# A change to a kernel

A Trainium2 kernel in raw Bass for eight cores. Each change is traced through the code before it is run; then its result is given, and at the end why.

## The inputs

From the reference program:

~~~python
kernel_name = 'mk_adaln_d1_jaxref_2048_075c8a'
~~~

The reference program's inputs, by name, type and shape, before any split over the cores:

~~~text
L0_attn_x: float32 [4, 2048, 2048]
L0_attn_wq: float32 [2048, 2048]
L0_attn_wk: float32 [2048, 2048]
L0_attn_wv: float32 [2048, 2048]
L0_attn_wo: float32 [2048, 2048]
L0_ffn_w1: float32 [8192, 2048]
L0_ffn_w2: float32 [8192, 2048]
L0_ffn_w3: float32 [2048, 8192]
L0_c: float32 [4, 2048]
L0_wmod: float32 [2048, 12288]
~~~

## The kernel

This version passes the check below. Parts that the changes do not touch are left out, as marked.

~~~python
import math
from contextlib import ExitStack
import numpy as np
import concourse.bass as bass
import concourse.mybir as mybir
from concourse.bass_utils import run_bass_kernel_spmd
F32 = mybir.dt.float32
BF16 = mybir.dt.bfloat16
AF = mybir.ActivationFunctionType
ALU = mybir.AluOpType
AX = mybir.AxisListType
B, T, D, NH, HD = 4, 2048, 2048, 16, 128
DFF = 8192
NKC = D // 128
NFC = DFF // 128
OWN = 1024
NTT = OWN // 128
SCALE_S = 1.0 / math.sqrt(HD)
MAGIC = 12582912.0
MODV = (2, 4, 3, 5)
TWO_PI = 2.0 * math.pi
CW1 = float(np.float32(TWO_PI))
CW2 = float(np.float32(np.float64(TWO_PI) - np.float64(np.float32(TWO_PI))))
CW3 = float(np.float64(TWO_PI) - np.float64(np.float32(TWO_PI)) - np.float64(CW2))
R2PI = float(np.float32(1.0 / TWO_PI))
PI_HALF = float(np.float32(math.pi / 2))
PI_HALF_LO = float(np.float64(math.pi / 2) - np.float64(np.float32(math.pi / 2)))
PI_F = float(np.float32(math.pi))
NU = NH * NTT
def unit_items(u):
    h, i = u // 8, u % 8
    if h < 12:
        g = h // 4 + 1
        p = [("K", h + 1, t) for t in range(4)] + [("Q", h + 1, t) for t in range(2)]
        p += [("V", g, 4 * (h % 4) + t) for t in range(4)]
        place = {0: (0, 1), 1: (2, "a"), 2: (3, "m0"), 3: (4, "a"),
                 4: (5, 6), 5: (7, "a"), 6: (8, "m1"), 7: (9, "a")}[i]
    elif h < 15:
        p = [("K", h + 1, t) for t in range(4)] + [("Q", h + 1, t) for t in range(2)]
        place = {0: (0, None), 1: (1, "a"), 2: (2, "m0"), 3: (None, "a"),
                 4: (3, None), 5: (4, "a"), 6: (5, "m1"), 7: (None, "a")}[i]
    else:
        p = []
        place = {0: (None, None), 1: (None, "a"), 2: ("m0", None), 3: (None, "a"),
                 4: (None, None), 5: (None, "a"), 6: ("m1", None), 7: (None, "a")}[i]
    out = []
    for w in place:
        if w is None or (w == "a" and u < 3):
            out.append(None)
        elif w == "a":
            out.append(("AV", (u - 3) // 2, 0))
        elif w == "m0" or w == "m1":
            out.append(("M", 2 * h + (w == "m1"), 0))
        else:
            out.append(p[w])
    return out
ITEMS = []
for tg in range(4):
    ITEMS.append(("K", 0, tg))
    if tg < 2:
        ITEMS.append(("Q", 0, tg))
    ITEMS += [("V", 0, 4 * tg + t) for t in range(4)]
for u in range(NU):
    ITEMS += [it for it in unit_items(u) if it]
ITEMS.append(("AV", 63, 0))
INDEX = {it: n for n, it in enumerate(ITEMS)}
FREED = []
for n, it in enumerate(ITEMS):
    FREED.append(n // 2 + 1)
DONE = {it: n + 1 for it, n in INDEX.items()}
ROPE_ORDER = [n for n, it in enumerate(ITEMS) if it[0] in "KQ"]
ROPED = {ITEMS[n]: m for m, n in enumerate(ROPE_ORDER)}
PIECES = [("k", 0), ("q", 0)]
for h in range(NH):
    if h < 15:
        PIECES += [("k", h + 1), ("q", h + 1)]
    PIECES += [("m", 4 * h + j) for j in range(4)]
PIECE = {pc: n for n, pc in enumerate(PIECES)}
def piece_item(n):
    kind, i = PIECES[n]
    return {"k": ("K", i, 3), "q": ("Q", i, 1), "m": ("M", i // 2, 0)}[kind]
def piece_done(n):
    return DONE[piece_item(n)]
UNIT_OF = {it: u for u in range(NU) for it in unit_items(u) if it}
PIECES_AT = {u: [n for n in range(5, len(PIECES))
                 if UNIT_OF.get(piece_item(n - 5), -1) + 1 == u] for u in range(NU)}
ABS_AT = [range(9 * u // 4, min(256, 9 * (u + 1) // 4)) for u in range(NU)]
ON_DVE = [n % 9 in (1, 4, 7) for n in range(256)]
ABS_CNT = [sum(1 for m in range(n + 1) if ON_DVE[m] == ON_DVE[n]) for n in range(256)]
NABS_D = sum(ON_DVE)
NABS = 256 - NABS_D
def build(nc):
    x_d = nc.dram_tensor("x", [T, D], F32, kind="ExternalInput").ap()
    cvec_d = nc.dram_tensor("cvec", [128, NKC], F32, kind="ExternalInput").ap()
    pos_d = nc.dram_tensor("pos", [1, T], F32, kind="ExternalInput").ap()
    wmc_d = nc.dram_tensor("wmc", [8, 128, NKC, 512], F32, kind="ExternalInput").ap()
    wmr_d = nc.dram_tensor("wmr", [D, 4 * D], F32, kind="ExternalInput").ap()
    wq_d = nc.dram_tensor("wq", [NH, 128, NKC, 128], F32, kind="ExternalInput").ap()
    wk_d = nc.dram_tensor("wk", [NH, 128, NKC, 128], F32, kind="ExternalInput").ap()
    wv_d = nc.dram_tensor("wv", [4, 128, NKC, 512], F32, kind="ExternalInput").ap()
    wo_d = nc.dram_tensor("wo", [4, 128, NKC, 512], F32, kind="ExternalInput").ap()
    w1_d = nc.dram_tensor("w1", [NFC, 128, NKC * 128], F32, kind="ExternalInput").ap()
    w2_d = nc.dram_tensor("w2", [NFC, 128, NKC * 128], F32, kind="ExternalInput").ap()
    w3_d = nc.dram_tensor("w3", [4 * 16, 128, 4 * 512], F32, kind="ExternalInput").ap()
    out_d = nc.dram_tensor("out", [OWN, D], F32, kind="ExternalOutput").ap()
    y_d = nc.dram_tensor("yspill", [NH, 128, OWN], BF16, kind="Internal").ap()
    x2_d = nc.dram_tensor("x2spill", [OWN, D], F32, kind="Internal").ap()
    row_d = nc.dram_tensor("modrow", [4, D], F32, kind="Internal").ap()
# ... lines 109 to 112 left out
    base = (nc.sbuf_base + 31) & ~31
    def sb(name, shape, dtype, kb):
        return nc.alloc_sbuf_tensor_at(name, shape, dtype, offset=base + int(kb * 1024)).ap()
    idf = sb("idf", [128, 128], F32, 0)
# ... lines 117 to 127 left out
    nm = sb("nm", [128, 8], F32, 4.28125)
    lsum = sb("lsum", [128, 8], F32, 4.3125)
# ... lines 130 to 142 left out
    pex = sb("pex", [128, 2 * 2048], BF16, 149)
# ... lines 144 to 191 left out
    PA = nc.alloc_psum_tensor("PA", [128, 2048], F32).ap()
    PB = nc.alloc_psum_tensor("PB", [128, 1024], F32).ap()
    PC = nc.alloc_psum_tensor("PC", [128, 1024], F32).ap()
    stack = ExitStack()
    def sem(name):
        return stack.enter_context(nc.semaphore(name))
    def sems(name, n):
        return [sem("%s%d" % (name, i)) for i in range(n)]
# ... lines 200 to 209 left out
    p_rot, p_kq, v_abs = sem("p_rot"), sem("p_kq"), sem("v_abs")
    v_max, v_bias, v_gate = sem("v_max"), sem("v_bias"), sem("v_gate")
    v_rec, v_norm, v_tc, v_row = sem("v_rec"), sem("v_norm"), sem("v_tc"), sem("v_row")
# ... lines 213 to 219 left out
    a_rope, a_silu, a_std, a_ln, a_exp = (
        sem("a_rope"), sem("a_silu"), sem("a_std"), sem("a_ln"), sem("a_exp"))
# ... lines 222 to 225 left out
    pe_mod, pe_ln, pe_g, pe_s, pe_t = (
        sem("pe_mod"), sem("pe_ln"), sem("pe_g"), sem("pe_s"), sem("pe_t"))
# ... lines 228 to 230 left out
    def part(t, i, n):
        return t[:, i * n:(i + 1) * n]
    G = [part(PC, 0, 512), part(PC, 1, 512)]
    TB = [part(PB, 0, 512).bitcast(BF16), part(PB, 1, 512).bitcast(BF16)]
    LNB = [part(PA, i, 512).bitcast(BF16) for i in range(4)] + TB
# ... lines 236 to 240 left out
    ACC = [part(PA, i, 512) for i in range(4)] + [part(PB, i, 512) for i in range(2)] + G
# ... lines 242 to 245 left out
    LAST_PROJ = DONE[("Q", 15, 1)]
    mxt, amx, ainv, s3, dd, ms, rs3, m3 = [part(tok8, i, 8) for i in range(8)]
    def freed_for(items):
        need = [0, 0]
        for it in items:
            n = INDEX[it]
            need[n % 2] = max(need[n % 2], FREED[n])
        return need
    def chunk(n):
        return flat[n // 128][(n % 128) * 131072:(n % 128 + 1) * 131072].rearrange(
            "(p n) -> p n", p=128)
    def ring_of(tau, hf):
        if tau >= 128:
            return 380 + 2 * (tau - 128) + hf
        return 3 * tau + hf - 4 if tau >= 2 else tau
    def weights(tau, hf):
        return part(wld0, 2 * tau + hf, 1024) if tau < 2 else part(wld, ring_of(tau, hf) % 4, 1024)
    RING = [(tau, 2) for tau in range(2)]
    RING += [(tau, hf) for tau in range(2, 128) for hf in range(3)]
    RING += [(tau, hf) for tau in range(128, 192) for hf in range(2)]
    def sync_program(e):
# ... lines 267 to 281 left out
        def load_abs(n):
            e.dma_start(out=part(absr, n % 4, 1024), in_=chunk(n)).then_inc(abs_ld[n % 4], 16)
# ... lines 284 to 287 left out
        for u in range(NU):
            for n in ABS_AT[u]:
                if n + 4 < 256:
                    e.wait_ge(v_abs if ON_DVE[n] else a_abs, ABS_CNT[n])
                    load_abs(n + 4)
            p = (u - 4) // 2
# ... lines 294 to 304 left out
            if u == 122:
                e.wait_ge(v_norm, 121)
                e.wait_ge(row_st, 64 * 3)
                e.dma_start(out=gab[:, :],
                            in_=row_d[0:1, :].broadcast_to((128, D))).then_inc(ga_ld, 16)
            if u in (118, 120, 124):
# ... lines 311 to 314 left out
                e.dma_start(out=ysb[:, h0 * OWN:h1 * OWN].rearrange("p (h t) -> p h t", h=h1 - h0),
                            in_=y_d[h0:h1, :, :].rearrange("h p t -> p h t")).then_inc(y_ld, 16)
        e.wait_ge(pe_g, DONE[("AV", 63, 0)])
        e.dma_start(out=part(xres, 0, 2048), in_=x_d[0:128, :]).then_inc(xr_ld[0], 16)
        e.wait_ge(a_abs, NABS)
# ... lines 320 to 338 left out
        def slot_free(n):
            m = n - 4
            if m < 0:
                e.wait_ge(v_h2, 2 * NTT)
            elif RING[m][1] == 2:
                e.wait_ge(a_abs, NABS + RING[m][0] + 1)
            else:
                e.wait_ge(v_t, 2 * RING[m][0] + RING[m][1] + 1)
        def load_tile(tau):
            src = (w1_d, w2_d)[tau % 2][tau // 2] if tau < 128 else w3_d[tau - 128]
            for hf in range(2 if tau >= 2 else 0):
                n = ring_of(tau, hf)
                slot_free(n)
                e.dma_start(out=part(wld, n % 4, 1024),
                            in_=part(src, hf, 1024)).then_inc(w_ld[n % 4], 16)
            if tau < 128:
                n = ring_of(tau, 2)
                slot_free(n)
                e.dma_start(out=part(wld, n % 4, 1024),
                            in_=chunk(256 + tau)).then_inc(w_ld[n % 4], 16)
        for tau in range(128):
            load_tile(tau)
        def load_x2(m):
            dgq, tt = m // 8, m % 8
            e.dma_start(out=xo[tt][:, :],
                        in_=x2_d[tt * 128:(tt + 1) * 128, dgq * 512:(dgq + 1) * 512]).then_inc(
                x2_ld[tt], 16)
        def store_out(m):
            dgq, tt = m // 8, m % 8
            e.wait_ge(v_out, m + 1)
            e.dma_start(out=out_d[tt * 128:(tt + 1) * 128, dgq * 512:(dgq + 1) * 512],
                        in_=xo[tt][:, :]).then_inc(out_st[tt], 16)
# ... lines 371 to 392 left out
    def gpsimd_program(e):
        def load_mod(m):
            if m >= 4:
                e.wait_ge(pe_mod, m - 3)
            e.dma_start(out=part(mring, m % 4, NKC * 512),
                        in_=wmc_d[m].rearrange("p k n -> p (k n)")).then_inc(mod_ld[m % 4], 16)
        def load_piece(n):
            kind, i = PIECES[n]
            if n >= 5:
                e.wait_ge(pe_g, piece_done(n - 5))
            if kind == "m":
                v, kc = MODV[i // 16] - 2, i % 16
                src = wmr_d[kc * 128:(kc + 1) * 128, v * D:(v + 1) * D]
            else:
                src = (wk_d if kind == "k" else wq_d)[i].rearrange("p k n -> p (k n)")
            e.dma_start(out=part(wrg, n % 5, 2048), in_=src).then_inc(wr_ld[n % 5], 16)
        def load_wv(g, q):
            if g:
                e.wait_ge(pe_g, DONE[("V", g - 1, 15)])
            e.dma_start(out=part(wvb, q, 2048),
                        in_=wv_d[g][:, 4 * q:4 * q + 4, :].rearrange("p k n -> p (k n)")).then_inc(
                wv_ld[q], 16)
        def load_wo(c, q):
            e.dma_start(out=part(wob[c], q, 2048),
                        in_=wo_d[c][:, 4 * q:4 * q + 4, :].rearrange("p k n -> p (k n)")).then_inc(
                wo_ld[c], 16)
        def rotate(kind, h, t):
# ... lines 420 to 425 left out
            if m:
                e.wait_ge(p_kq, m)
            e.tensor_tensor(out=rt2[0:32, :], in0=src[32:64, :], in1=sinT[32:64, cs],
                            op=ALU.mult).then_inc(p_rot)
# ... lines 430 to 436 left out
            e.tensor_tensor(out=dst[0:64, cs], in0=src[0:64, :], in1=rt2[:, :],
                            op=ALU.add).then_inc(p_kq)
        for m in range(7):
            load_mod(m)
# ... lines 441 to 451 left out
        for u in range(NU):
# ... lines 453 to 458 left out
            if 98 <= u < 114 and u % 2 == 0:
                e.wait_ge(pe_g, DONE[("AV", 47, 0)])
                load_wo((u - 98) // 8, (u - 98) // 2 % 4)
            elif 118 <= u < 126:
# ... lines 463 to 470 left out
        for f in range(NFC):
# ... lines 472 to 474 left out
            e.tensor_tensor(out=sqacc[:, :], in0=sqacc[:, :], in1=ubuf[:, :],
                            op=ALU.add).then_inc(p_sq)
    def vector_program(e):
        e.memset(cst[:, 0:1], 1e-5)
# ... lines 479 to 494 left out
        for q in range(4):
# ... lines 496 to 501 left out
            e.tensor_scalar(out=rn[:, :], in0=ra[:, :], scalar1=R2PI, scalar2=MAGIC,
                            op0=ALU.mult, op1=ALU.add).then_inc(v_rope)
            e.wait_ge(v_rope, n + 2)
            e.tensor_scalar_add(out=rn[:, :], in0=rn[:, :], scalar1=-MAGIC).then_inc(v_rope)
# ... lines 506 to 508 left out
            e.scalar_tensor_tensor(out=rr[:, :], in0=rn[:, :], scalar=-CW1, in1=ra[:, :],
                                   op0=ALU.mult, op1=ALU.add).then_inc(v_rope)
            for i, cw in enumerate((CW2, CW3)):
                e.wait_ge(v_rope, n + 4 + i)
                e.scalar_tensor_tensor(out=rr[:, :], in0=rn[:, :], scalar=-cw, in1=rr[:, :],
                                       op0=ALU.mult, op1=ALU.add).then_inc(v_rope)
            e.wait_ge(v_rope, n + 6)
            if tb == 0:
# ... lines 517 to 519 left out
            else:
                e.tensor_scalar(out=ra[:, :], in0=rr[:, :], scalar1=-PI_F, scalar2=CW1,
                                op0=ALU.is_lt, op1=ALU.mult).then_inc(v_rope)
                e.wait_ge(v_rope, n + 7)
                e.tensor_tensor(out=rr[:, :], in0=rr[:, :], in1=ra[:, :], op=ALU.add).then_inc(v_rope)
            e.wait_ge(v_rope, n + 8)
            e.tensor_scalar(out=ra[:, :], in0=rr[:, :], scalar1=PI_F, scalar2=-CW1,
                            op0=ALU.is_gt, op1=ALU.mult).then_inc(v_rope)
            e.wait_ge(v_rope, n + 9)
            e.tensor_tensor(out=rr[:, :], in0=rr[:, :], in1=ra[:, :], op=ALU.add).then_inc(v_rope)
            e.wait_ge(v_rope, n + 10)
            e.tensor_scalar(out=rr[:, :], in0=rr[:, :], scalar1=-PI_F, scalar2=PI_F,
                            op0=ALU.max, op1=ALU.min).then_inc(v_rope)
        def ln_evict(m):
            tg, kp = m // 8, m % 8
            e.wait_ge(pe_ln, m + 1)
            for kc in (2 * kp, 2 * kp + 1):
                e.tensor_scalar(out=h_sb[:, kc * T + tg * 512:kc * T + (tg + 1) * 512],
                                in0=part(LNB[m % 6], kc % 2, 512), scalar1=modc[:, kc:kc + 1],
                                scalar2=modc[:, 16 + kc:17 + kc], op0=ALU.mult,
                                op1=ALU.add).then_inc(v_ln)
        def ln_stats(t):
            q = t % 4
            if t >= 4 and t % 2 == 0:
                e.wait_ge(v_ag, t - 2)
            e.wait_ge(x_ld[q], 16 * (t // 4 + 1))
            for c in range(4):
                i = e.bn_stats(out=st4[:, q * 24 + c * 6:q * 24 + (c + 1) * 6],
                               in_=xrg[:, q * 2048 + c * 512:q * 2048 + (c + 1) * 512])
            i.then_inc(v_bn)
        def ln_means(p):
            if p >= 2:
                e.wait_ge(v_rs, 2 * p - 2)
                e.wait_ge(a_std, p - 1)
            e.wait_ge(v_bn, 2 * p + 2)
            for q in (2 * p % 4, 2 * p % 4 + 1):
                e.bn_aggr(out=mv4[:, 2 * q:2 * q + 2], in_=part(st4, q, 24)).then_inc(v_ag)
        def ln_scales(p):
            q = 2 * p % 4
            e.wait_ge(a_std, p + 1)
            if p >= 2:
                e.wait_ge(v_xh, 2 * p - 2)
            e.reciprocal(out=ln4[:, 4 + q:6 + q], in_=ln4[:, q:q + 2]).then_inc(v_rs)
            e.wait_ge(v_rs, 2 * p + 1)
            e.scalar_tensor_tensor(out=ln4[:, 8 + q:10 + q],
                                   in0=mv4.rearrange("p (q t) -> p q t", t=2)[:, q:q + 2, 0],
                                   scalar=-1.0, in1=ln4[:, 4 + q:6 + q], op0=ALU.mult,
                                   op1=ALU.mult).then_inc(v_rs)
            e.wait_ge(v_rs, 2 * p + 2)
        def ln_apply(t):
            q = t % 4
            if t >= 6:
                e.wait_ge(pe_ln, 8 * ((t - 6) // 4 + 1))
            e.tensor_scalar(out=xh[t % 6], in0=part(xrg, q, 2048), scalar1=ln4[:, 4 + q:5 + q],
                            scalar2=ln4[:, 8 + q:9 + q], op0=ALU.mult, op1=ALU.add).then_inc(v_xh)
        def ln_pair(p):
            ln_stats(2 * p)
            ln_stats(2 * p + 1)
            ln_means(p)
            ln_scales(p)
            ln_apply(2 * p)
            ln_apply(2 * p + 1)
# ... lines 582 to 584 left out
        e.tensor_reduce(out=modc[:, :], in_=G[0][:, 0:64].rearrange("p (n t) -> p n t", t=2),
                        axis=AX.X, op=ALU.add).then_inc(v_ca)
        e.wait_ge(v_ca, 1)
        e.tensor_scalar_add(out=modc[:, 0:16], in0=modc[:, 0:16], scalar1=1.0).then_inc(v_ca)
# ... lines 589 to 597 left out
        def add_row(i):
# ... lines 599 to 607 left out
            e.tensor_tensor(out=modacc[:, :], in0=G[n % 2], in1=modacc[:, :],
                            op=ALU.add).then_inc(g_free[n % 2])
            if i % 8 == 7:
                e.wait_ge(g_free[n % 2], FREED[n])
                if v == 0 or v == 3:
                    ng = 4 if v else 0
                    e.tensor_scalar(out=modt[:, :], in0=modacc[:, :], scalar1=0.0, scalar2=2.0,
                                    op0=ALU.is_ge, op1=ALU.mult).then_inc(v_gate)
                    e.wait_ge(v_gate, ng + 1)
                    e.tensor_scalar_add(out=modt[:, :], in0=modt[:, :], scalar1=-1.0).then_inc(v_gate)
                    e.wait_ge(v_gate, ng + 2)
                    e.tensor_tensor(out=modacc[:, :], in0=modacc[:, :], in1=modt[:, :],
                                    op=ALU.mult).then_inc(v_gate)
                    e.wait_ge(v_gate, ng + 3)
                    e.tensor_scalar_max(out=modacc[:, :], in0=modacc[:, :],
                                        scalar1=0.25).then_inc(v_gate)
                    e.wait_ge(v_gate, ng + 4)
                    e.tensor_tensor(out=modacc[:, :], in0=modacc[:, :], in1=modt[:, :],
                                    op=ALU.mult).then_inc(v_row)
                else:
                    e.tensor_scalar_add(out=modacc[:, :], in0=modacc[:, :],
                                        scalar1=1.0 if v == 1 else 0.0).then_inc(v_row)
        def unit_evict(it):
            if it and it[0] == "M":
                add_row(it[1])
        def copy_t(u):
            for hf in range(2):
                e.wait_ge(pe_t, 2 * u + hf + 1)
                e.tensor_copy(out=ptr4[:, 8 * hf:8 * hf + 8, u % 4 * 128:(u % 4 + 1) * 128],
                              in_=TB[hf].rearrange("p (k s) -> p k s", k=8)).then_inc(v_tc)
        def abs_sum(n):
            e.wait_ge(abs_ld[n % 4], 16 * (n // 4 + 1))
            e.tensor_reduce(out=accw[:, n:n + 1], in_=part(absr, n % 4, 1024), axis=AX.X,
                            op=ALU.add, apply_absolute_value=True).then_inc(v_abs)
        for u in range(NU):
            e.wait_ge(pe_s, u + 1)
            e.tensor_reduce(out=nm[:, u % 4:u % 4 + 1], in_=PA[:, :], axis=AX.X, op=ALU.max,
                            negate=True).then_inc(v_max)
            e.wait_ge(v_max, u + 1)
            e.tensor_scalar_mul(out=nm[:, 4 + u % 4:5 + u % 4], in0=nm[:, u % 4:u % 4 + 1],
                                scalar1=SCALE_S).then_inc(v_bias)
            if u:
                unit_evict(unit_items(u - 1)[1])
            if u:
                copy_t(u - 1)
            e.wait_ge(a_exp, u + 1)
            e.reciprocal(out=lsum[:, 4 + u % 4:5 + u % 4],
                         in_=lsum[:, u % 4:u % 4 + 1]).then_inc(v_rec)
            e.wait_ge(v_rec, u + 1)
            e.tensor_scalar_mul(out=part(pex, u % 2, 2048), in0=part(pex, u % 2, 2048),
                                scalar1=lsum[:, 4 + u % 4:5 + u % 4]).then_inc(v_norm)
            unit_evict(unit_items(u)[0])
            for n in ABS_AT[u]:
                if ON_DVE[n]:
                    abs_sum(n)
        copy_t(NU - 1)
        e.wait_ge(a_abs, NABS)
        e.wait_ge(v_abs, NABS_D)
        e.tensor_reduce(out=wss[:, 0:2], in_=accw[:, 0:256].rearrange("p (w n) -> p w n", w=2),
                        axis=AX.X, op=ALU.add).then_inc(v_ws)
        def residual(tt, c):
            xt = part(xres, tt % 2, 2048)
            if c == 0:
                e.wait_ge(xr_ld[tt % 2], 16 * (tt // 2 + 1))
            e.wait_ge(pe_wo, 4 * tt + 2 * c + 2)
            if tt or c:
                e.wait_ge(v_x2, 2 * tt + c)
            e.tensor_tensor(out=atmp[:, :], in0=part(PA, c, 1024), in1=part(gab, c, 1024),
                            op=ALU.mult).then_inc(v_ev)
            e.wait_ge(v_ev, 2 * tt + c + 1)
            e.tensor_tensor(out=part(xt, c, 1024), in0=part(xt, c, 1024), in1=atmp[:, :],
                            op=ALU.add).then_inc(v_x2)
        def modulate(tt):
            h2 = h2b[tt % 2][:, :]
            if tt == 0:
                e.wait_ge(cs_ld, 32)
            if tt >= 2:
                e.wait_ge(a_qs, tt - 1)
            e.wait_ge(a_mean, tt + 1)
            e.scalar_tensor_tensor(out=h2, in0=part(xres, tt % 2, 2048), scalar=mv[:, 0:1],
                                   in1=cbb[:, :], op0=ALU.add, op1=ALU.mult).then_inc(v_h2)
            e.wait_ge(a_std2, tt + 1)
            e.reciprocal(out=mv[:, 3:4], in_=mv[:, 2:3]).then_inc(v_rs2)
            e.wait_ge(v_rs2, tt + 1)
            e.wait_ge(v_h2, 2 * tt + 1)
            e.scalar_tensor_tensor(out=h2, in0=h2, scalar=mv[:, 3:4], in1=sbb[:, :],
                                   op0=ALU.mult, op1=ALU.add).then_inc(v_h2)
            e.wait_ge(v_h2, 2 * tt + 2)
            if tt:
                e.wait_ge(v_tk, 6 * tt)
            e.tensor_reduce(out=tk[:, 1:2], in_=h2, axis=AX.X, op=ALU.max,
                            apply_absolute_value=True).then_inc(v_mx2)
        def token_scale(tt):
            n = 6 * tt
            if tt == 0:
                e.wait_ge(pe_ws, 1)
                e.tensor_scalar(out=wsm[:, 0:2], in0=G[0][:, 0:2], scalar1=1.0 / (DFF * D),
                                scalar2=1e-5, op0=ALU.mult, op1=ALU.max).then_inc(v_ws)
                e.wait_ge(v_ws, 2)
                e.reciprocal(out=rws[:, 0:2], in_=wsm[:, 0:2]).then_inc(v_ws)
            e.wait_ge(a_rt, tt + 1)
            e.reciprocal(out=tk[:, 3:4], in_=tk[:, 2:3]).then_inc(v_tk)
            e.wait_ge(v_mx2, tt + 1)
            e.wait_ge(v_tk, n + 1)
            e.tensor_scalar(out=tk[:, 4:5], in0=tk[:, 1:2], scalar1=tk[:, 3:4], scalar2=1e-5,
                            op0=ALU.mult, op1=ALU.max).then_inc(v_tk)
            e.wait_ge(v_tk, n + 2)
            e.reciprocal(out=tk[:, 5:6], in_=tk[:, 4:5]).then_inc(v_tk)
            if tt:
                e.wait_ge(a_qm, tt)
# ... lines 718 to 729 left out
        def put_du(tt):
            e.wait_ge(pe_du, tt + 1)
            e.tensor_copy(out=part(du1, tt, 128), in_=G[1][:, 0:128]).then_inc(v_du)
# ... lines 733 to 743 left out
        def make_tern(tau):
            if 3 <= tau < 131:
                e.wait_ge(pe_f, 2 * (tau - 3) + (2 if tau > 3 else 3))
            elif tau >= 131 and tau % 16 == 2:
                e.wait_ge(pe_acc, 8 * ((tau - 131) // 16 + 1))
# ... lines 749 to 751 left out
            for hf in range(2):
                e.wait_ge(a_mg, 2 * tau + hf + 1)
                e.tensor_scalar(out=part(tn, hf, 1024), in0=weights(tau, hf),
                                scalar1=MAGIC, scalar2=-1.0, op0=ALU.subtract,
                                op1=ALU.max).then_inc(v_t)
            e.wait_ge(v_t, 2 * tau + 2)
            e.tensor_scalar_min(out=tn, in0=tn, scalar1=1.0).then_inc(v_tern)
        def gate_mult(f):
# ... lines 760 to 764 left out
            if f:
                e.wait_ge(v_mx, 2 * f)
                e.tensor_tensor(out=mxb[:, :], in0=mxb[:, :], in1=part(hff, f, OWN),
                                op=ALU.max).then_inc(v_mx)
            else:
                e.tensor_copy(out=mxb[:, :], in_=part(hff, 0, OWN)).then_inc(v_mx)
            e.wait_ge(v_mx, 2 * f + 1)
            e.scalar_tensor_tensor(out=mxb[:, :], in0=part(hff, f, OWN), scalar=-1.0,
                                   in1=mxb[:, :], op0=ALU.mult, op1=ALU.max).then_inc(v_mx)
        e.wait_ge(a_qs, NTT - 1)
        make_tern(0)
# ... lines 776 to 778 left out
        for f in range(NFC):
            if f:
                gate_mult(f - 1)
            if f == NFC - 1:
                e.wait_ge(a_abs, NABS + 128)
                e.tensor_reduce(out=wss[:, 2:3], in_=accw[:, 256:384], axis=AX.X,
                                op=ALU.add).then_inc(v_ws)
                e.wait_ge(pe_ws, 2)
                e.tensor_scalar(out=wsm[:, 2:3], in0=PA[:, 0:1], scalar1=1.0 / (DFF * D),
                                scalar2=1e-5, op0=ALU.mult, op1=ALU.max).then_inc(v_ws)
                e.wait_ge(v_ws, 5)
                e.reciprocal(out=rws[:, 2:3], in_=wsm[:, 2:3]).then_inc(v_ws)
            if f < NFC - 1:
                make_tern(2 * f + 2)
            e.wait_ge(pe_f, 4 * f + 2 if f else 3)
            if f:
                e.wait_ge(p_sq, f)
# ... lines 796 to 800 left out
        e.tensor_reduce(out=mxt, in_=PA[:, 0:512].bitcast(BF16).rearrange("p (t n) -> p t n", t=8),
                        axis=AX.X, op=ALU.max, apply_absolute_value=True).then_inc(v_bd)
        e.wait_ge(v_bd, 1)
        e.tensor_tensor(out=mxt, in0=mxt, in1=d2c[:, :], op=ALU.mult).then_inc(v_bd)
        e.wait_ge(v_bd, 2)
        e.tensor_scalar_max(out=amx, in0=mxt, scalar1=1e-8).then_inc(v_bd)
        e.wait_ge(v_bd, 3)
        e.reciprocal(out=ainv, in_=amx).then_inc(v_bd)
        e.wait_ge(v_bd, 4)
        e.scalar_tensor_tensor(out=s3, in0=ainv, scalar=127.0, in1=d2c[:, :], op0=ALU.mult,
# ... lines 811 to 816 left out
        e.wait_ge(pe_bd, 2)
        e.tensor_copy(out=sbc[:, :], in_=PA[:, 1024:2048]).then_inc(v_bd)
        e.wait_ge(v_bd, 7)
        def quant3(k3):
            if k3 == 3:
                e.wait_ge(pe_bd, 3)
            elif k3 % 2 and k3 >= 4:
                e.wait_ge(a_q3, k3 // 2 - 1)
            e.tensor_tensor(out=qt3[k3 % 4][:, :], in0=part(hff, k3, OWN), in1=sbc[:, :],
                            op=ALU.mult).then_inc(v_qt)
            if k3 % 2 == 0:
                e.wait_ge(v_qt, k3 + 1)
                e.tensor_scalar(out=part(hff, k3, OWN), in0=qt3[k3 % 4][:, :], scalar1=MAGIC,
                                scalar2=MAGIC, op0=ALU.add, op1=ALU.subtract).then_inc(v_q3)
        def out_scale():
            e.tensor_tensor(out=dd, in0=d2c[:, :], in1=d2c[:, :], op=ALU.mult).then_inc(v_bd)
            e.wait_ge(pe_bd, 3)
            e.wait_ge(v_bd, 8)
            e.scalar_tensor_tensor(out=ms, in0=PB[:, 0:8], scalar=1.0 / DFF, in1=dd, op0=ALU.mult,
                                   op1=ALU.mult).then_inc(v_bd)
        def out_scale2():
            e.wait_ge(a_bd, 1)
            e.reciprocal(out=rs3, in_=ms).then_inc(v_bd)
            e.wait_ge(v_bd, 10)
            e.tensor_tensor(out=m3, in0=mxt, in1=rs3, op=ALU.mult).then_inc(v_bd)
            e.wait_ge(v_bd, 11)
            e.tensor_scalar(out=m3, in0=m3, scalar1=1e-5, scalar2=1.0 / 127.0, op0=ALU.max,
                            op1=ALU.mult).then_inc(v_bd)
            e.wait_ge(v_bd, 12)
            e.tensor_scalar_mul(out=m3, in0=m3, scalar1=wsm[:, 2:3]).then_inc(v_bd)
            e.wait_ge(v_bd, 13)
            e.wait_ge(gb_ld, 16)
        def finish(m):
            dgq, tt = m // 8, m % 8
            if m == 0:
                e.wait_ge(a_q3, NFC // 2)
            e.wait_ge(pe_acc, m + 1)
            e.scalar_tensor_tensor(out=part(etmp, m % 2, 512), in0=ACC[tt], scalar=m3[:, tt:tt + 1],
                                   in1=part(gbb, dgq, 512), op0=ALU.mult,
                                   op1=ALU.mult).then_inc(v_acc)
            e.wait_ge(x2_ld[tt], 16 * (dgq + 1))
            e.wait_ge(v_acc, m + 1)
            e.tensor_tensor(out=xo[tt][:, :], in0=xo[tt][:, :], in1=part(etmp, m % 2, 512),
                            op=ALU.add).then_inc(v_out)
        for j in range(64):
            if j < 16:
# ... lines 863 to 873 left out
    def scalar_program(e):
        e.wait_ge(v_const, 1)
        e.activation(out=tab[:, 4:5], in_=tab[:, 3:4], func=AF.Ln).then_inc(a_rope)
        e.wait_ge(ld_small, 80)
        e.wait_ge(a_rope, 1)
        for j in range(2):
            e.activation(out=tab[:, 5 + 2 * j:6 + 2 * j], in_=tab[:, j:j + 1], func=AF.Identity,
                         scale=tab[:, 4:5]).then_inc(a_rope)
        e.wait_ge(a_rope, 3)
        e.activation(out=tab[:, 6:7], in_=tab[:, 5:6], func=AF.Exp, scale=-1.0 / 64.0).then_inc(a_rope)
        e.activation(out=tab[:, 7:8], in_=tab[:, 7:8], func=AF.Exp, scale=-1.0 / 64.0).then_inc(a_rope)
        e.wait_ge(a_rope, 5)
        e.activation(out=tab[:, 7:8], in_=tab[:, 7:8], func=AF.Identity,
                     scale=tab[:, 2:3]).then_inc(a_rope)
        e.activation(out=cvec[:, NKC:2 * NKC], in_=cvec[:, 0:NKC], func=AF.Silu).then_inc(a_silu)
        for q in range(4):
            e.wait_ge(v_rope, 11 * q + 11)
            e.activation(out=(cosT, sinT)[q % 2][:, (q // 2) * 1024:(q // 2 + 1) * 1024],
                         in_=rr[:, :], func=AF.Sin).then_inc(a_rope)
        def ln_std(p):
            q = 2 * p % 4
            e.wait_ge(v_ag, 2 * p + 2)
            if p >= 2:
                e.wait_ge(v_rs, 2 * p - 2)
            e.activation(out=ln4[:, q:q + 2],
                         in_=mv4.rearrange("p (q t) -> p q t", t=2)[:, q:q + 2, 1],
                         func=AF.Sqrt, bias=cst[:, 0:1]).then_inc(a_std)
        def ln_evict(m):
            tg, kp = m // 8, m % 8
            e.wait_ge(pe_ln, m + 1)
            for kc in (2 * kp, 2 * kp + 1):
                e.activation(out=h_sb[:, kc * T + tg * 512:kc * T + (tg + 1) * 512],
                             in_=part(LNB[m % 6], kc % 2, 512), func=AF.Identity,
                             scale=modc[:, kc:kc + 1], bias=modc[:, 16 + kc:17 + kc]).then_inc(a_ln)
        def evict(it):
            if it is None or it[0] == "M":
                return
            n = INDEX[it]
            ps = G[n % 2]
            e.wait_ge(pe_g, n + 1)
            if it[0] in "KQ":
                m = ROPED[it]
                if m >= 2:
                    e.wait_ge(p_kq, m - 1)
                e.activation(out=raw[m % 2][:, :], in_=ps[:, :],
                             func=AF.Identity).then_inc(g_free[n % 2])
            elif it[0] == "V":
                _, g, t = it
                e.activation(out=part(part(vsb, g % 2, NKC * 512), t, 512), in_=ps[:, :],
                             func=AF.Identity).then_inc(g_free[n % 2])
            else:
                p = it[1]
                if p < 60:
                    if p >= 2:
                        e.wait_ge(y_st[p % 2], 16 * (p // 2))
                    dst = part(yst, p % 2, 256)
                else:
                    dst = part(part(ysb, 15, OWN), p - 60, 256)
                e.activation(out=dst, in_=ps[:, 0:256], func=AF.Identity).then_inc(g_free[n % 2])
        for p in range(3):
            ln_std(p)
        e.wait_ge(v_ca, 2)
        for kp in range(0, 8, 2):
            ln_evict(kp)
        for tg in range(4):
            evict(("K", 0, tg))
            if tg < 2:
                evict(("Q", 0, tg))
                ln_std(2 * tg + 3)
            for t in range(4):
                evict(("V", 0, 4 * tg + t))
                if tg < 3 and t == 0:
                    ln_std(min(2 * tg + 4, 7))
                if tg < 3 and t:
                    for kp in ((0,), (2,), (4, 6))[t - 1]:
                        ln_evict(8 * tg + 8 + kp)
        def abs_sum(n, buf, ld, cnt):
            e.wait_ge(ld, cnt)
            e.activation(out=buf, in_=buf, func=AF.Abs, accum_out=accw[:, n:n + 1]).then_inc(a_abs)
        for u in range(NU):
            if u:
                evict(unit_items(u - 1)[1])
            e.wait_ge(v_bias, u + 1)
            if u >= 2:
                e.wait_ge(pe_t, 2 * u - 2)
            e.activation(out=part(pex, u % 2, 2048), in_=PA[:, :], func=AF.Exp,
                         bias=nm[:, 4 + u % 4:5 + u % 4], scale=SCALE_S,
                         accum_out=lsum[:, u % 4:u % 4 + 1]).then_inc(a_exp)
            evict(unit_items(u)[0])
            for n in ABS_AT[u]:
                if not ON_DVE[n]:
                    abs_sum(n, part(absr, n % 4, 1024), abs_ld[n % 4], 16 * (n // 4 + 1))
        evict(unit_items(NU - 1)[1])
        evict(("AV", 63, 0))
        def stats2(tt):
            xt = part(xres, tt % 2, 2048)
            e.wait_ge(v_x2, 2 * tt + 2)
            if tt >= 2:
                e.wait_ge(pe_qt, 2 * tt - 2)
            if tt:
                e.wait_ge(a_std2, tt)
            e.activation(out=qtb[tt % 2][:, :], in_=xt, func=AF.Identity,
                         accum_out=tk[:, 8:9]).then_inc(a_st2)
            if tt:
                e.wait_ge(v_h2, 2 * tt)
            e.wait_ge(a_st2, 2 * tt + 1)
            e.activation(out=mv[:, 0:1], in_=tk[:, 8:9], func=AF.Identity,
                         scale=-1.0 / D).then_inc(a_mean)
            e.wait_ge(a_mean, tt + 1)
            e.activation(out=qtb[tt % 2][:, :], in_=xt, func=AF.Square, bias=mv[:, 0:1],
                         accum_out=mv[:, 1:2]).then_inc(a_st2)
            e.wait_ge(a_st2, 2 * tt + 2)
            e.activation(out=mv[:, 2:3], in_=mv[:, 1:2], func=AF.Sqrt, scale=1.0 / D,
                         bias=cst[:, 0:1]).then_inc(a_std2)
        def square2(tt):
            e.wait_ge(v_h2, 2 * tt + 2)
            if tt >= 2:
                e.wait_ge(pe_qt, 2 * tt - 2)
            e.activation(out=qtb[tt % 2][:, :], in_=h2b[tt % 2][:, :], func=AF.Square,
                         accum_out=tk[:, 7:8]).then_inc(a_sq2)
            e.wait_ge(a_sq2, tt + 1)
            e.activation(out=tk[:, 2:3], in_=tk[:, 7:8], func=AF.Sqrt, scale=1.0 / D,
                         bias=cst[:, 1:2]).then_inc(a_rt)
        def quantise(tt):
            e.wait_ge(v_tk, 6 * tt + 4)
            e.activation(out=h2b[tt % 2][:, :], in_=h2b[tt % 2][:, :], func=AF.Identity,
                         scale=tk[:, 6:7], bias=cst[:, 2:3]).then_inc(a_qm)
            e.wait_ge(a_qm, tt + 1)
            e.activation(out=qtb[tt % 2][:, :], in_=h2b[tt % 2][:, :], func=AF.Identity,
                         bias=cst[:, 3:4]).then_inc(a_qs)
        def copy_q(tt):
            for hf in range(2):
                e.wait_ge(pe_qt, 2 * tt + hf + 1)
                e.activation(out=q123[:, 8 * hf:8 * hf + 8, tt * 128:(tt + 1) * 128],
                             in_=TB[hf].rearrange("p (k s) -> p k s", k=8),
                             func=AF.Identity).then_inc(a_q12)
        def round_w(tau):
            col = tau % 2 if tau < 128 else 2
# ... lines 1012 to 1017 left out
            for hf in range(2):
# ... lines 1019 to 1021 left out
                e.activation(out=weights(tau, hf), in_=weights(tau, hf), func=AF.Identity,
                             scale=rws[:, col:col + 1], bias=cst[:, 2:3]).then_inc(a_mg)
            if 2 <= tau < 128:
                sum_w3(tau)
        def sum_w3(tau):
            n = ring_of(tau, 2)
            abs_sum(256 + tau, part(wld, n % 4, 1024), w_ld[n % 4], 16 * (n // 4 + 1))
        def square_h(f):
            e.wait_ge(v_h, f + 1)
            e.activation(out=ubuf[:, :], in_=part(hff, f, OWN), func=AF.Square).then_inc(a_sqh)
        for tt in range(NTT + 1):
            if tt == NTT - 1:
# ... lines 1034 to 1046 left out
        for f in range(NFC):
# ... lines 1048 to 1051 left out
            e.wait_ge(v_u1, f + 1)
            e.activation(out=ubuf[:, :], in_=ubuf[:, :], func=AF.Silu).then_inc(a_su)
            round_w(2 * f + 3 if f < NFC - 1 else 128)
        square_h(NFC - 1)
        round_w(129)
        for j in range(62):
            round_w(130 + j)
            if j < 16:
                for k3 in (4 * j + 1, 4 * j + 3):
                    e.wait_ge(v_qt, k3 + 1)
                    e.activation(out=qt3[k3 % 4][:, :], in_=qt3[k3 % 4][:, :], func=AF.Identity,
                                 bias=cst[:, 2:3]).then_inc(a_m3)
                    e.wait_ge(a_m3, k3 // 2 + 1)
                    e.activation(out=part(hff, k3, OWN), in_=qt3[k3 % 4][:, :], func=AF.Identity,
                                 bias=cst[:, 3:4]).then_inc(a_q3)
            if j == 1:
                e.wait_ge(v_bd, 9)
                e.activation(out=ms, in_=ms, func=AF.Sqrt, bias=cst[:, 1:2]).then_inc(a_bd)
    def tensor_program(e):
        e.wait_ge(v_hl, 4)
# ... lines 1072 to 1081 left out
        def ln_transpose(tg, kps):
            e.wait_ge(v_xh, 4 * tg + 4)
            for kp in kps:
                m = 8 * tg + kp
                if m == 0:
                    e.wait_ge(v_ca, 2)
                if m >= 6:
                    e.wait_ge((a_ln, v_ln)[m % 2], 2 * ((m - 6) // 2 + 1))
                for kc in (2 * kp, 2 * kp + 1):
                    for tq in range(4):
                        i = e.matmul(part(LNB[m % 6], 4 * (kc % 2) + tq, 128),
                                     part(xh[(4 * tg + tq) % 6], kc, 128), idb[:, :],
                                     is_transpose=True)
                i.then_inc(pe_ln)
        def bank_wait(n):
            if n >= 2:
                e.wait_ge(g_free[n % 2], FREED[n - 2])
        def project(kind, h, t):
# ... lines 1100 to 1115 left out
            i.then_inc(pe_g)
        def weigh_values(p):
            n, h = INDEX[("AV", p, 0)], p // 4
            vs = part(vsb, (h // 4) % 2, NKC * 512)
            bank_wait(n)
            if p % 16 == 0:
                for b, cnt in enumerate(freed_for([("V", h // 4, t) for t in range(16)])):
                    e.wait_ge(g_free[b], cnt)
            e.wait_ge(v_tc, 4 * p + 4)
            for kk in range(NKC):
                i = e.matmul(G[n % 2][:, 0:256],
                             vs[:, kk * 512 + (h % 4) * 128:kk * 512 + (h % 4 + 1) * 128],
                             ptr[:, kk * 512 + (p % 2) * 256:kk * 512 + (p % 2 + 1) * 256],
                             start=(kk == 0), stop=(kk == NKC - 1))
            i.then_inc(pe_g)
        def mod_rows(i):
            n = INDEX[("M", i, 0)]
            bank_wait(n)
            for r in range(2):
                pc = PIECE[("m", 2 * i + r)]
                kc = (2 * i + r) % 16
                e.wait_ge(wr_ld[pc % 5], 16 * (pc // 5 + 1))
                for j in range(4):
                    ins = e.matmul(G[n % 2][32 * j:32 * j + 32, :], part(smat, kc, 32),
                                   part(part(wrg, pc % 5, 2048), j, 512),
                                   start=(r == 0), stop=(r == 1))
            ins.then_inc(pe_g)
        def item(it):
            if it is None:
                return
            if it[0] == "AV":
                weigh_values(it[1])
            elif it[0] == "M":
                mod_rows(it[1])
            else:
                project(*it)
        def scores(u):
            h, i = u // 8, u % 8
            if i == 0:
                e.wait_ge(p_kq, 6 * (h + 1))
            if u:
                e.wait_ge(a_exp, u)
            for kb in range(4):
                ins = e.matmul(part(PA, kb, 512), part(part(qsb, h % 2, OWN), i, 128),
                               part(part(ksb, h % 2, T), kb, 512), start=True, stop=True)
            ins.then_inc(pe_s)
        def transpose_p(u):
            e.wait_ge(v_norm, u + 1)
            for hf in range(2):
                if u:
                    e.wait_ge(v_tc, 2 * u - 1 + hf)
                for j in range(8):
                    i = e.matmul(part(TB[hf], j, 128), part(part(pex, u % 2, 2048), 8 * hf + j, 128),
                                 idb[:, :], is_transpose=True)
                i.then_inc(pe_t)
        ln_transpose(0, range(8))
        for tg in range(4):
            e.wait_ge(a_ln, 8 * tg + 8)
            e.wait_ge(v_ln, 8 * tg + 8)
            project("K", 0, tg)
            if tg < 2:
                project("Q", 0, tg)
            for t in range(4):
                project("V", 0, 4 * tg + t)
                if tg < 3 and t:
                    ln_transpose(tg + 1, ((0, 1), (2, 3), (4, 5, 6, 7))[t - 1])
        for u in range(NU):
            scores(u)
            if u:
                transpose_p(u - 1)
            item(unit_items(u)[0])
            item(unit_items(u)[1])
        transpose_p(NU - 1)
        weigh_values(63)
        def transpose_q(tt):
            e.wait_ge(a_qs, tt + 1)
            for hf in range(2):
                if tt:
                    e.wait_ge(a_q12, 2 * tt - 1 + hf)
                for j in range(8):
                    i = e.matmul(part(TB[hf], j, 128), part(qtb[tt % 2], 8 * hf + j, 128),
                                 idb[:, :], is_transpose=True)
                i.then_inc(pe_qt)
            e.wait_ge(v_dg, tt + 1)
            if tt:
                e.wait_ge(v_du, tt)
            e.matmul(G[1][:, 0:128], onf[:, :], dg1[tt % 2][:, :], start=True, stop=True).then_inc(pe_du)
        e.wait_ge(y_ld, 48)
        for b, cnt in enumerate(freed_for([("AV", p, 0) for p in range(60, 64)])):
            e.wait_ge(g_free[b], cnt)
        e.wait_ge(a_exp, NU)
        for tt in range(NTT):
            for c in range(4):
                if tt == 0:
                    e.wait_ge(wo_ld[c], 64)
                else:
                    e.wait_ge(v_ev, 2 * tt - 1 + c // 2)
                for kc in range(NKC):
                    i = e.matmul(part(PA, c, 512),
                                 ysb[:, kc * OWN + tt * 128:kc * OWN + (tt + 1) * 128],
                                 part(wob[c], kc, 512), start=(kc == 0), stop=(kc == NKC - 1))
                i.then_inc(pe_wo)
                if tt == 0 and c == 1:
                    e.wait_ge(v_ws, 1)
                    e.matmul(G[0][:, 0:2], onf[:, :], wss[:, 0:2], start=True,
                             stop=True).then_inc(pe_ws)
                if tt >= 2 and c == 3:
                    transpose_q(tt - 2)
        transpose_q(NTT - 2)
        def product(f, w, us, th):
            tn = part(tern, (2 * f + w) % 3, 2048)
            for kc in range(NKC):
                i = e.matmul(part(us[f % 2], th, 512), part(tn, kc, 128),
                             q12[:, kc * OWN + th * 512:kc * OWN + (th + 1) * 512],
                             start=(kc == 0), stop=(kc == NKC - 1))
            i.then_inc(pe_f)
        e.wait_ge(a_q12, 8)
        e.wait_ge(v_ev, 16)
        for w, us in enumerate((U1, U2)):
            e.wait_ge(v_tern, w + 1)
            product(0, w, us, 0)
# ... lines 1237 to 1239 left out
        for f in range(NFC):
            for w, us in enumerate((U1, U2)):
# ... lines 1242 to 1246 left out
                if f == NFC - 1 and w == 0:
                    e.wait_ge(v_h, NFC - 1)
                    e.wait_ge(v_ws, 4)
                    e.matmul(PA[:, 0:1], onf[:, :], wss[:, 2:3], start=True,
                             stop=True).then_inc(pe_ws)
        e.wait_ge(v_mx, 2 * NFC)
        e.wait_ge(v_ws, 5)
# ... lines 1254 to 1298 left out
def _host_prep(inputs, b, half):
    x = np.asarray(inputs["L0_attn_x"][b])
    own = half * OWN
    pos = (np.arange(T) + own) % T
    c = np.asarray(inputs["L0_c"][b])
    return {"x": np.ascontiguousarray(x[pos]).astype(np.float32),
            "cvec": np.ascontiguousarray(c.reshape(NKC, 128).T).astype(np.float32),
            "pos": pos.astype(np.float32).reshape(1, T)}
def _til(w, no, ni):
    return np.ascontiguousarray(
        np.asarray(w).reshape(no // 128, 128, ni // 128, 128).transpose(0, 3, 2, 1)
    ).astype(np.float32)
def _wide(w):
    return np.ascontiguousarray(
        np.asarray(w).T.reshape(NKC, 128, 4, 512).transpose(2, 1, 0, 3)).astype(np.float32)
# ... lines 1314 to 1336 left out
    for core in range(8):
# ... lines 1338 to 1343 left out
    for core in range(8):
# ... lines 1345 to 1349 left out
~~~

## The check

Each version is built for the chip and then run in the instruction-level simulator with its race detector on. The run must end, and the outputs must be finite and agree with the reference within bounds. A version can fail by a data race, a semaphore race, a deadlock, NaN or inf, wrong values, a read of memory that it has not written, or a refusal by the build. The simulator fills memory that was never written with NaN and refuses most reads of bytes that still belong to an earlier tile.

## Change 1, to the kernel above

~~~diff
--- before.py
+++ after.py
@@ -33,22 +33,22 @@
         g = h // 4 + 1
         p = [("K", h + 1, t) for t in range(4)] + [("Q", h + 1, t) for t in range(2)]
         p += [("V", g, 4 * (h % 4) + t) for t in range(4)]
-        place = {0: (0, 1), 1: (2, "a"), 2: (3, "m0"), 3: (4, "a"),
-                 4: (5, 6), 5: (7, "a"), 6: (8, "m1"), 7: (9, "a")}[i]
+        place = {0: (0, "a"), 1: (1, 2), 2: (3, "a"), 3: (4, "m0"),
+                 4: (5, "a"), 5: (6, 7), 6: (8, "a"), 7: (9, "m1")}[i]
     elif h < 15:
         p = [("K", h + 1, t) for t in range(4)] + [("Q", h + 1, t) for t in range(2)]
-        place = {0: (0, None), 1: (1, "a"), 2: (2, "m0"), 3: (None, "a"),
-                 4: (3, None), 5: (4, "a"), 6: (5, "m1"), 7: (None, "a")}[i]
+        place = {0: (0, "a"), 1: (1, None), 2: (2, "a"), 3: (3, "m0"),
+                 4: (4, "a"), 5: (5, None), 6: ("m1", "a"), 7: (None, None)}[i]
     else:
         p = []
-        place = {0: (None, None), 1: (None, "a"), 2: ("m0", None), 3: (None, "a"),
-                 4: (None, None), 5: (None, "a"), 6: ("m1", None), 7: (None, "a")}[i]
+        place = {0: (None, "a"), 1: ("m0", None), 2: (None, "a"), 3: (None, None),
+                 4: (None, "a"), 5: ("m1", None), 6: (None, "a"), 7: (None, None)}[i]
     out = []
     for w in place:
-        if w is None or (w == "a" and u < 3):
+        if w is None or (w == "a" and u < 4):
             out.append(None)
         elif w == "a":
-            out.append(("AV", (u - 3) // 2, 0))
+            out.append(("AV", (u - 4) // 2, 0))
         elif w == "m0" or w == "m1":
             out.append(("M", 2 * h + (w == "m1"), 0))
         else:
@@ -62,7 +62,7 @@
     ITEMS += [("V", 0, 4 * tg + t) for t in range(4)]
 for u in range(NU):
     ITEMS += [it for it in unit_items(u) if it]
-ITEMS.append(("AV", 63, 0))
+ITEMS += [("AV", 62, 0), ("AV", 63, 0)]
 INDEX = {it: n for n, it in enumerate(ITEMS)}
 FREED = []
 for n, it in enumerate(ITEMS):
@@ -639,27 +639,41 @@
             e.wait_ge(abs_ld[n % 4], 16 * (n // 4 + 1))
             e.tensor_reduce(out=accw[:, n:n + 1], in_=part(absr, n % 4, 1024), axis=AX.X,
                             op=ALU.add, apply_absolute_value=True).then_inc(v_abs)
+        def row_max(u):
+            for hf in range(2):
+                e.wait_ge(pe_s, 2 * u + hf + 1)
+                c = 2 * (u % 2) + hf
+                e.tensor_reduce(out=nm[:, c:c + 1], in_=part(PA, hf, 1024), axis=AX.X, op=ALU.max,
+                                negate=True).then_inc(v_max)
+            e.wait_ge(v_max, 2 * u + 2)
+            c = 2 * (u % 2)
+            e.tensor_scalar(out=nm[:, 4 + u % 4:5 + u % 4], in0=nm[:, c:c + 1],
+                            scalar1=nm[:, c + 1:c + 2], scalar2=SCALE_S, op0=ALU.min,
+                            op1=ALU.mult).then_inc(v_bias)
+        def normalise(u):
+            c = 2 * (u % 2)
+            e.wait_ge(a_exp, 2 * u + 2)
+            e.tensor_tensor(out=lsum[:, 4 + u % 2:5 + u % 2], in0=lsum[:, c:c + 1],
+                            in1=lsum[:, c + 1:c + 2], op=ALU.add).then_inc(v_rec)
+            e.wait_ge(v_rec, 2 * u + 1)
+            e.reciprocal(out=lsum[:, 6 + u % 2:7 + u % 2],
+                         in_=lsum[:, 4 + u % 2:5 + u % 2]).then_inc(v_rec)
+            e.wait_ge(v_rec, 2 * u + 2)
+            e.tensor_scalar_mul(out=part(pex, u % 2, 2048), in0=part(pex, u % 2, 2048),
+                                scalar1=lsum[:, 6 + u % 2:7 + u % 2]).then_inc(v_norm)
         for u in range(NU):
-            e.wait_ge(pe_s, u + 1)
-            e.tensor_reduce(out=nm[:, u % 4:u % 4 + 1], in_=PA[:, :], axis=AX.X, op=ALU.max,
-                            negate=True).then_inc(v_max)
-            e.wait_ge(v_max, u + 1)
-            e.tensor_scalar_mul(out=nm[:, 4 + u % 4:5 + u % 4], in0=nm[:, u % 4:u % 4 + 1],
-                                scalar1=SCALE_S).then_inc(v_bias)
+            row_max(u)
+            if u >= 2:
+                copy_t(u - 2)
             if u:
-                unit_evict(unit_items(u - 1)[1])
-            if u:
-                copy_t(u - 1)
-            e.wait_ge(a_exp, u + 1)
-            e.reciprocal(out=lsum[:, 4 + u % 4:5 + u % 4],
-                         in_=lsum[:, u % 4:u % 4 + 1]).then_inc(v_rec)
-            e.wait_ge(v_rec, u + 1)
-            e.tensor_scalar_mul(out=part(pex, u % 2, 2048), in0=part(pex, u % 2, 2048),
-                                scalar1=lsum[:, 4 + u % 4:5 + u % 4]).then_inc(v_norm)
-            unit_evict(unit_items(u)[0])
+                normalise(u - 1)
+            for it in unit_items(u):
+                unit_evict(it)
             for n in ABS_AT[u]:
                 if ON_DVE[n]:
                     abs_sum(n)
+        copy_t(NU - 2)
+        normalise(NU - 1)
         copy_t(NU - 1)
         e.wait_ge(a_abs, NABS)
         e.wait_ge(v_abs, NABS_D)
@@ -956,14 +970,17 @@
             e.wait_ge(v_bias, u + 1)
             if u >= 2:
                 e.wait_ge(pe_t, 2 * u - 2)
-            e.activation(out=part(pex, u % 2, 2048), in_=PA[:, :], func=AF.Exp,
-                         bias=nm[:, 4 + u % 4:5 + u % 4], scale=SCALE_S,
-                         accum_out=lsum[:, u % 4:u % 4 + 1]).then_inc(a_exp)
+            for hf in range(2):
+                c = 2 * (u % 2) + hf
+                e.activation(out=part(pex, 2 * (u % 2) + hf, 1024), in_=part(PA, hf, 1024),
+                             func=AF.Exp, bias=nm[:, 4 + u % 4:5 + u % 4], scale=SCALE_S,
+                             accum_out=lsum[:, c:c + 1]).then_inc(a_exp)
             evict(unit_items(u)[0])
             for n in ABS_AT[u]:
                 if not ON_DVE[n]:
                     abs_sum(n, part(absr, n % 4, 1024), abs_ld[n % 4], 16 * (n // 4 + 1))
         evict(unit_items(NU - 1)[1])
+        evict(("AV", 62, 0))
         evict(("AV", 63, 0))
         def stats2(tt):
             xt = part(xres, tt % 2, 2048)
@@ -1152,13 +1169,16 @@
         def scores(u):
             h, i = u // 8, u % 8
             if i == 0:
-                e.wait_ge(p_kq, 6 * (h + 1))
-            if u:
-                e.wait_ge(a_exp, u)
+                e.wait_ge(p_kq, 6 * h + 5 if h else 6)
+            elif i == 4:
+                e.wait_ge(p_kq, 6 * h + 6)
             for kb in range(4):
+                if u and kb % 2 == 0:
+                    e.wait_ge(a_exp, 2 * u - 1 + kb // 2)
                 ins = e.matmul(part(PA, kb, 512), part(part(qsb, h % 2, OWN), i, 128),
                                part(part(ksb, h % 2, T), kb, 512), start=True, stop=True)
-            ins.then_inc(pe_s)
+                if kb % 2:
+                    ins.then_inc(pe_s)
         def transpose_p(u):
             e.wait_ge(v_norm, u + 1)
             for hf in range(2):
@@ -1181,10 +1201,12 @@
                     ln_transpose(tg + 1, ((0, 1), (2, 3), (4, 5, 6, 7))[t - 1])
         for u in range(NU):
             scores(u)
-            if u:
-                transpose_p(u - 1)
+            if u >= 2:
+                transpose_p(u - 2)
             item(unit_items(u)[0])
             item(unit_items(u)[1])
+        transpose_p(NU - 2)
+        weigh_values(62)
         transpose_p(NU - 1)
         weigh_values(63)
         def transpose_q(tt):
@@ -1203,7 +1225,7 @@
         e.wait_ge(y_ld, 48)
         for b, cnt in enumerate(freed_for([("AV", p, 0) for p in range(60, 64)])):
             e.wait_ge(g_free[b], cnt)
-        e.wait_ge(a_exp, NU)
+        e.wait_ge(a_exp, 2 * NU)
         for tt in range(NTT):
             for c in range(4):
                 if tt == 0:
~~~

### Trace

1. The hunks in order.
- `unit_items`: the `place` tables move. "a" goes to even `i`, AV index becomes `(u - 4) // 2`, and M items go to i=3/7 (h<12), 3/6 (h 12-14), 1/5 (h=15).
- `ITEMS`: AV 62 and AV 63 are appended.
- DVE: `row_max` halves PA, `nm` columns 0-3 plus 4+u%4. `normalise` uses `lsum` 0-3, 4-5, 6-7, one unit late. `copy_t` runs two units late. Both M positions are evicted in their own unit.
- ACT: exp is in halves, two `a_exp` per unit, and AV 62 is evicted at the tail.
- PE: `scores` gives two `pe_s` per unit and has new `p_kq` and `a_exp` waits. `transpose_p(u - 2)`, a new tail, and `a_exp` 2*NU.

2. Is every item issued once? For h<12 the entries are 0; 1,2; 3; 4; 5; 6,7; 8; 9. For h 12-14 they are 0 to 5. AV at u=4 is 0, at u=64 is 30, at u=126 is 61; then 62 and 63. M 2h and 2h+1 occur once per head. `INDEX`, `DONE` and `FREED` are recomputed, so the set is complete.

3. Can `g_free` be met by a wrong increment, given ACT and DVE both raise it? `bank_wait` makes item n wait `g_free[n % 2]` at `FREED[n - 2]`. The item cannot finish before its predecessor in that bank is freed, so increments per bank are serial. The M move does not alter this.

4. PSUM halves. `pe_s` 2u+1 follows kb=1, so banks 0-1 are complete; 2u+2 follows kb=3. At u=1, kb=0 waits `a_exp` 1 and kb=2 waits 2. At u=64 they are 127 and 128; at u=127, 253 and 254. Exp of half 0 in unit u-1 is increment 2u-1, which matches. Does DVE still read when PE overwrites? Exp waits `v_bias` u+1, and that instruction follows `e.wait_ge(v_max, 2 * u + 2)`. Both reductions are complete. DVE on banks 0-1 of u+1 beside ACT on banks 2-3 of u is different banks.

5. Operands and value of the bias. `nm` holds negated maxima; min of two negatives times SCALE_S is the negated global maximum scaled. One `[P,1]` pointer scalar plus an immediate is a legal form.
Reuse of `nm` columns 2(u%2)+hf: is the unit u-2 reader finished? `row_max(u)` waits `pe_s` 2u+1; that scores matmul waited `a_exp` 2u-1, which waited `v_bias` u. The reader at u-2 is increment u-1, so it is ordered. Column 4+u%4 is rewritten four units later, behind older exps.

6. `lsum`. Exp(u) writes columns 0-1 or 2-3, and `normalise(u)` waits `a_exp` 2u+2. Then `v_rec` 2u+1 and 2u+2 order sum, reciprocal and multiply. ACT rewrites these at u+2 after `v_bias` u+3, issued by DVE after `normalise(u)` had waited for `v_rec` 2u+2; the sum has completed.
Column 6+u%2 is read by the multiply (`v_norm` u+1). The next write is in `normalise(u+2)`, after `a_exp` 2u+6. That exp waited `pe_t` 2u+2, whose transpose waited `v_norm` u+1. Highest column is 7 of 8.

7. `pex`. `part(pex, 2 * (u % 2) + hf, 1024)` covers exactly the 2048 columns of slot u%2. Exp(u) waits `pe_t` 2u-2, which is both halves of `transpose_p(u-2)`. For u=2 that is 2; for u=127 it is 252.

8. Does this wait close a cycle? PE unit u: `scores(u)` needs exp(u-1). `transpose_p(u-2)` needs `v_norm` u-1 and at most `v_tc` 2u-4, both from DVE unit u-1. DVE unit u: `row_max(u)` needs scores(u), `copy_t(u-2)` needs the PE transpose, and `normalise(u-1)` needs exp(u-1). ACT unit u needs `v_bias` u+1 and `pe_t` 2u-2. All edges point to things already reachable.
Item 0 needs item 1 of u-1 or older freed; ACT frees position 1 at the start of unit u, before exp(u). M at unit 3 position 1 is evicted by DVE in unit 3, and its PE predecessors do not need later DVE work.

9. `ptr4` ring. AV p reads slots 2p%4 and the next, waiting `v_tc` 4p+4, which is `copy_t(2p+1)`; DVE does this in unit 2p+3, and PE runs AV p in unit 2p+4. The overwriting `copy_t(2p+4)` waits for a transpose issued in PE unit 2p+6, behind AV p. The Trainium skill's TensorE page states that matmuls start and end in program order, so `pe_t` covers AV p.
TB: `transpose_p(u)` hf 0 waits `v_tc` 2u-1, the first copy of u-1; hf 1 waits 2u.

10. Tail. PE: `transpose_p(126)` waits `v_norm` 127, given in DVE unit 127. AV 62 waits `v_tc` 252, given by `copy_t(125)` in that unit. `transpose_p(127)` waits `v_norm` 128 and `v_tc` 253-254. DVE does `copy_t(126)`, `normalise(127)`, `copy_t(127)` in that order. No wait crosses. AV 61 (unit 126) precedes `transpose_p(126)`, which reuses slot 2. ACT evicts 62 then 63. The output projection's `freed_for` covers 60-63 and `a_exp` 256.

11. `p_kq`. For h>=1 the order is K0-K3, Q0, Q1, so 6h+5 means Q0 is rotated, tokens 0-511, i=0..3. i=4 waits 6h+6. Head 0 interleaves Q1 before K3 and still waits 6. For h 12-14, Q1 is at i=5, well before the next head.

12. Weight pieces. K3 is in i=2, Q1 in 4, M in 3 and 7. Piece n loads one unit after the item of n-5: m(4h+3) at 3, k(h+2) at 5, q(h+2) and m(4h+4) at 4, m(4h+5) and m(4h+6) at the next head's 0. First uses are i=7, the next head's 0, 0, 3, 3 and 7. For h 12-14, m(4h+3) loads at i=4 and is used at 6. For h=15, m60-m63 load by u=119, used at 121 and 125. No piece arrives late.

13. `vsb` and V weights. Group g first writes in unit 32(g-1)+5; the last AV of g-2 is in 32(g-1)+2. V(g,15) stays at i=7. `load_wo` at u=98 waits AV 47, now in PE unit 98. Its bank predecessor belongs to unit 97, so the later rotation of unit 98 is not needed.

14. Sync. `p = (u - 4) // 2` now coincides with the AV's own unit. If the hidden store waits for eviction, ACT does it at the start of unit u+1, before the abs work of u+1; the abs loads of unit u were already issued. AV 59 is issued in 122, before the y load at 124. For `gab`, `v_norm` 121 now comes after `row_max(121)`, so scores(121) and AV 58 have finished.
The bodies at lines 294-304, 311-314 and 463-470 are unseen. A wait there on the old `pe_s`, `a_exp`, `v_max` or `v_rec` counts would be too weak; nothing printed shows one.

15. No printed line gives a fault. The riskiest new access is the half-PA overwrite by `scores(u+1)`, closed by `e.wait_ge(a_exp, 2 * u - 1 + kb // 2)`. The `ptr4` reuse is next, closed by PE order ahead of `pe_t`. The remaining risk is in unseen loads near the end of attention. The forecast is a pass.

Verdict before the run: it passes the check (chance of passing: 82 in 100).

### Result

The version passed the check. It also gave the right result on a Trainium2 chip.

## Why change 1 passed

A near version failed with a data race:

~~~text
RaceCondition: Single-core race (core 0)
READ(ksb_65) without proper synchronization with prior op WRITE(ksb_65) which is Pool instruction #50, but this READ is only synchronized with Pool instructions through #46.
Prior Instruction I-2105 :  PL TensorCopy out=[dt.bfloat16@ksb_65_set+263680:[[4096, 64], [1, 512]]] in=[dt.float32@raw1_76_set+32768:[[512, 64], [1, 512]]] 
Current Instruction I-13101 :  PE Matmult out=[dt.float32@PA_set+1536:[[2048, 128], [1, 512]]] in=[dt.bfloat16@ksb_65_set+1536:[[4096, 128], [1, 512]], dt.bfloat16@qsb_66_set:[[2048, 128], [1, 128]]] start_tensor_calc=True stop_tensor_calc=True tile_size=(128, 128) tile_position=(0, 0)  update:S[pe_s]++1
~~~

From that version to this one:

~~~diff
--- before.py
+++ after.py
@@ -1170,5 +1170,5 @@
             h, i = u // 8, u % 8
             if i == 0:
-                e.wait_ge(p_kq, 6 * h + 5)
+                e.wait_ge(p_kq, 6 * h + 5 if h else 6)
             elif i == 4:
                 e.wait_ge(p_kq, 6 * h + 6)
@@ -1202,8 +1202,9 @@
         for u in range(NU):
             scores(u)
+            if u >= 2:
+                transpose_p(u - 2)
             item(unit_items(u)[0])
             item(unit_items(u)[1])
-            if u:
-                transpose_p(u - 1)
+        transpose_p(NU - 2)
         weigh_values(62)
         transpose_p(NU - 1)
~~~

The easiest place to break was the relaxed `p_kq` wait in `scores`. At i=0 the matmul loop reads all four 512-column blocks of `ksb`, but only the first 128 columns of `qsb`; units i=0 to 3 together read its first half. For h>=1 `unit_items` issues K0 to K3, then Q0, Q1, so `6 * h + 5` covers every K tile plus Q0, and the i=4 wait of `6 * h + 6` adds Q1. Head 0 is built by the `tg` loop instead: K0, Q0, K1, Q1, K2, K3. A count of 5 there leaves K3 out, and `if h else 6` restores it.

The near version waited for `6 * h + 5` at head 0 too. Its message names the pair. The Pool TensorCopy writes `ksb_65_set+263680`, and 263680 = 64 * 4096 + 1536, so it writes partitions 64 to 127 from column 1536. The PE Matmult reads `ksb_65_set+1536` into `PA_set+1536`, which is kb=3. That is K3 of head 0, Pool #50, while the read is ordered only through #46. The rule comes from the code: a count on an ordered stream covers only the items issued up to it. The moved `transpose_p` does not touch this pair.

The trace in hindsight. The forecast was right. Step 11 decided it: "Head 0 interleaves Q1 before K3 and still waits 6" is the fact that the near version's run confirms, although step 15 names the half-PA overwrite as the riskiest access. Step 12 has one false entry: in "First uses are i=7, the next head's 0, 0, 3, 3 and 7" the second 0 stands for q(h+2). Q tile 0 is `p[4]`, placed by `3: (4, "m0")`, so its first use is the next head's i=3. The piece has more time than stated, so the conclusion stands. Step 14 rested on left-out bodies in `sync_program` and `gpsimd_program`; the pass settles for the simulator that no old count there was too weak.

To carry over. When a semaphore wait is relaxed from a whole group to part of it, list the producer's order separately for the prologue and the steady loop, and check that the smaller count covers every tile the first reader touches in each.
